# A change to a kernel

A Trainium2 kernel in raw Bass. Each change is traced through the code before it is run; then its result is given, and at the end why.

## The inputs

From the reference program:

~~~python
kernel_name = 'mk_adj_ffn_d1_adj_r2_2e9622'
_drawn_inputs = setup_inputs
def setup_inputs(seed: int=0):
    np.random.seed(seed)
    _w = jnp.asarray
    def _rec_inputs():
        import jax
        import jax.numpy as jnp
        _gk = jax.random.key(seed)
        x = -0.0005207 + 1.001 * jax.random.normal(jax.random.fold_in(_gk, 1), (64, 128, 128), jnp.float32)
        _w = (1.0 + jnp.arange(128, dtype=jnp.float32)) ** (-0.5)
        _w = _w / _w.mean()
        _pij = jnp.clip(0.0625 * _w[:, None] * _w[None, :], 0.0, 1.0)
        _a = jax.random.uniform(jax.random.fold_in(_gk, 2), (64, 128, 128)) < _pij
        adj = _a.astype(jnp.int32)
        return (x, adj)
    x, adj = _rec_inputs()
    def _L0_gnn_setup():
        import jax, jax.numpy as jnp
        import numpy as np
        ALPHA = 0.2
        NEG_INF = -9000000000000000.0
        key = jax.random.key(seed)
        k_h, k_adj, k_W, k_a = jax.random.split(key, 4)
        B, N, Din, Dout = (8, 512, 128, 128)
        h = jax.random.normal(k_h, (B, N, Din), dtype=jnp.float32)
        adj = jax.random.randint(k_adj, (B, N, N), 0, 2, dtype=jnp.int32)
        W = jax.random.normal(k_W, (Dout, Din), dtype=jnp.float32) * (1.0 / np.sqrt(Din))
        lim = np.float32(1.414 * np.sqrt(6.0 / (2 * Dout + 1)))
        a = jax.random.uniform(k_a, (2 * Dout, 1), dtype=jnp.float32, minval=-lim, maxval=lim)
        return {'h': h, 'adj': adj, 'W': W, 'a': a}
    _L0_gnn_all = _L0_gnn_setup()
    _L0_gnn_in = {k: v for k, v in _L0_gnn_all.items() if k in ('W', 'a')}
    del _L0_gnn_all
    def _L0_ffn_setup():
        import jax, jax.numpy as jnp
        import numpy as np
        D_MODEL = 128
        N_EXPERTS = 16
        HIDDEN = 256
        SCALE = 0.02
        key = jax.random.key(seed)
        ks = jax.random.split(key, 5)
        x = jax.random.normal(ks[0], (4, 4096, D_MODEL), dtype=jnp.float32)
        gate_w = jax.random.normal(ks[1], (D_MODEL, N_EXPERTS), dtype=jnp.float32) * SCALE
        gate_b = jnp.zeros((N_EXPERTS,), dtype=jnp.float32)
        w1 = jax.random.normal(ks[2], (N_EXPERTS, D_MODEL, HIDDEN), dtype=jnp.float32) * SCALE
        w2 = jax.random.normal(ks[3], (N_EXPERTS, D_MODEL, HIDDEN), dtype=jnp.float32) * SCALE
        w3 = jax.random.normal(ks[4], (N_EXPERTS, HIDDEN, D_MODEL), dtype=jnp.float32) * SCALE
        return {'x': x, 'gate_w': gate_w, 'gate_b': gate_b, 'w1': w1, 'w2': w2, 'w3': w3}
    _L0_ffn_all = _L0_ffn_setup()
    _L0_ffn_in = {k: v for k, v in _L0_ffn_all.items() if k in ('gate_w', 'gate_b', 'w1', 'w2', 'w3')}
    del _L0_ffn_all
    return {'x': x, 'adj': adj, 'L0_gnn_W': _L0_gnn_in['W'], 'L0_gnn_a': _L0_gnn_in['a'], 'L0_ffn_gate_w': _L0_ffn_in['gate_w'], 'L0_ffn_gate_b': _L0_ffn_in['gate_b'], 'L0_ffn_w1': _L0_ffn_in['w1'], 'L0_ffn_w2': _L0_ffn_in['w2'], 'L0_ffn_w3': _L0_ffn_in['w3']}
def setup_inputs(seed=0):
    import zlib
    import numpy as np
    out = dict(_drawn_inputs(seed))
    spreads = {'L0_ffn_gate_b': (0.0, 0.8)}
    factors = {'L0_ffn_gate_w': 8.0, 'L0_ffn_w1': 8.0, 'L0_ffn_w2': 8.0, 'L0_ffn_w3': 8.0}
    for name, (base, spread) in spreads.items():
        noise = np.random.default_rng([zlib.crc32(name.encode()), seed]).standard_normal(out[name].shape)
        drawn = base * np.exp(spread * noise) if base else spread * noise
        out[name] = jnp.asarray(drawn.astype(out[name].dtype))
    for name, factor in factors.items():
        out[name] = (out[name] * factor).astype(out[name].dtype)
    return out
~~~

## The kernel

This version passes the check below. Parts that the changes do not touch are left out, as marked.

~~~python
import concourse.bass as bass
from concourse import mybir
from contextlib import ExitStack
F32 = mybir.dt.float32
BF16 = mybir.dt.bfloat16
I32 = mybir.dt.int32
U32 = mybir.dt.uint32
ALU = mybir.AluOpType
ACT = mybir.ActivationFunctionType
AX = mybir.AxisListType
def gat_moe_kernel(nc: bass.Bass, x, adj, gnn_w, gnn_a, gate_w, gate_b, w1, w2, w3, out):
    NG, N, D = x.shape
    P = 128
    assert N == P and D == P
    GG = 4
    NI = NG // GG
    NE = gate_w.shape[1]
    HID = w1.shape[2]
    HC = HID // P
    SLOPE, EPS = 0.2, 1e-5
    MASKED = 9e15 / SLOPE
    NSEG = 2
    TS = NG // NSEG
    IS = NI // NSEG
    QT = 4
    NT = -(-(2 * TS + NE - 1) // QT) * QT
    QS = NT // QT
    NQ = NSEG * QS
    ZC = NT // IS
    assert ZC * IS == NT
    xs = [nc.dram_tensor(f"sorted_rows{s}", (NT * P, D), F32, kind="Internal").ap() for s in range(NSEG)]
    ys = [nc.dram_tensor(f"expert_rows{s}", (NT * P, D), F32, kind="Internal").ap() for s in range(NSEG)]
    ctx = ExitStack()
    with ctx:
        def sb(name, shape, dt=F32):
            return ctx.enter_context(nc.sbuf_tensor(name, shape, dt))
        def sem(name):
            return ctx.enter_context(nc.semaphore(name))
        X = sb("X", [P, NG, D])
        H2 = sb("H2", [P, NG, D])
        W12 = sb("W12", [P, NE * 2 * HID])
        W3 = sb("W3", [P, NE * HC * D])
        LG = sb("LG", [P, NG, NE])
        GATE = sb("GATE", [P, 2, NG])
        ROW = sb("ROW", [P, NSEG, 2, TS], U32)
        EID = sb("EID", [1, NSEG * NT], I32)
        ident = sb("ident", [P, P])
        before = sb("before", [P, P])
# ... lines 49 to 74 left out
        lr = sb("lr", [P, 2, GG * N])
# ... lines 76 to 78 left out
        prob = sb("prob", [P, 2, GG * N])
# ... lines 80 to 82 left out
        TE = TS * NE
# ... lines 84 to 94 left out
        r_t = sb("r_t", [P, 4, NE])
        r_row = sb("r_row", [P, 2, TS])
        r_idf = sb("r_idf", [1, NT])
        r_id = sb("r_id", [1, NT, NE - 1])
        xs_t = sb("xs_t", [P, 2, QT, D])
        xT = sb("xT", [P, 2, QT * P])
        sil = sb("sil", [P, 2, HID])
        hid = sb("hid", [P, 2, HID])
        hidT = sb("hidT", [P, 2, HID])
        yo = sb("yo", [P, 2, QT * D])
        got = hT[:].rearrange("p a (b k d) -> p (a b) k d", b=2, d=D)
        part = h[:, 0, :].rearrange("p (a d) -> p a d", d=D)
        res = h[:, 1, :].rearrange("p (a d) -> p a d", d=D)
        bank = [ctx.enter_context(nc.psum_tensor(f"bank{i}", [P, 512], F32)) for i in range(8)]
        loaded = [sem(f"loaded{i}") for i in range(2)]
        small_in = sem("small_in")
        weights_in = sem("weights_in")
        zeroed = [sem(f"zeroed{s}") for s in range(NSEG)]
        consts = sem("consts")
        const_steps = sem("const_steps")
# ... lines 115 to 128 left out
        r_chosen, r_counted, r_cnt, r_pos = sem("r_chosen"), sem("r_counted"), sem("r_cnt"), sem("r_pos")
        r_read = sem("r_read")
        rows_ready, eid_ready = sem("rows_ready"), sem("eid_ready")
        scattered = [sem(f"scattered{s}") for s in range(NSEG)]
        xs_in, xs_turned, xT_ready = sem("xs_in"), sem("xs_turned"), sem("xT_ready")
        up_done, silu_ready, hid_ready = sem("up_done"), sem("silu_ready"), sem("hid_ready")
        hid_turned, hidT_ready, down_done = sem("hid_turned"), sem("hidT_ready"), sem("down_done")
        yo_ready, y_stored = sem("yo_ready"), sem("y_stored")
        gathered = [sem(f"gathered{i}") for i in range(4)]
        part_ready, res_ready = sem("part_ready"), sem("res_ready")
        out_stored = [sem(f"out_stored{i}") for i in range(2)]
        block = ctx.enter_context(nc.Block())
        C0 = NQ - 1 - 2 * (TS // 4)
        def later(n, least):
            return not isinstance(n, int) or n >= least
        def phases(eng, iteration, route):
            def peeled(i):
                steps = {k: 0 <= i - k < NI for k in range(-1, 5)}
                iteration(i, i % 2, lambda k: steps[k])
            for i in range(6):
                peeled(i)
            with eng.Fori(0, (IS + 4 - 6) // 2) as r:
                i = r * 2 + 6
                iteration(i, 0)
                iteration(i + 1, 1)
            route(0)
            with eng.Fori(0, (NI - 2 - (IS + 4)) // 2) as r:
                i = r * 2 + (IS + 4)
                iteration(i, 0)
                iteration(i + 1, 1)
            for i in range(NI - 2, NI + 4):
                peeled(i)
            route(1)
        x_v = x.rearrange("g n d -> n g d")
        adj_v = adj.rearrange("g n m -> n g m")
        out_v = out.rearrange("g n d -> n g d")
        @block.sync
        def _(sp):
            def load_group(i, par):
                if later(i, 2):
                    sp.wait_ge(mask_ready, i - 1)
                    sp.wait_ge(bn1, i - 1)
                sp.dma_start(X[:, bass.ds(i * GG, GG), :], x_v[:, bass.ds(i * GG, GG), :]).then_inc(loaded[par], 16)
                sp.dma_start(adj_t[:, par, :].rearrange("p (g m) -> p g m", g=GG),
                             adj_v[:, bass.ds(i * GG, GG), :]).then_inc(loaded[par], 16)
            def zero_rows(s, c):
                sp.dma_start(xs[s][bass.ds(c * ZC * P, ZC * P), :].rearrange("(t p) n -> p t n", p=P),
                             zeros[:].rearrange("p (t n) -> p t n", n=D)).then_inc(zeroed[s], 16)
            def keep(k, par):
                sp.wait_ge(h2_ready, k + 1)
                sp.dma_start(H2[:, bass.ds(k * GG, GG), :],
                             h2[:, par, :].rearrange("p (g d) -> p g d", d=D)).then_inc(h2_kept[par], 16)
            w12 = W12[:].rearrange("p (e k h) -> p e k h", e=NE, k=2)
            def load_expert(e):
                for k, w in enumerate((w1, w2)):
                    sp.dma_start(w12[:, bass.ds(e, 1), k, :],
                                 w[bass.ds(e, 1), :, :].rearrange("e d h -> d e h")).then_inc(weights_in, 16)
                sp.dma_start(W3[:, bass.ds(e * (HC * D), HC * D)].rearrange("p (c o) -> p c o", c=HC),
                             w3[bass.ds(e, 1), :, :].rearrange("e (c p) o -> p (e c) o", p=P)).then_inc(weights_in, 16)
            load_group(0, 0)
            sp.dma_start(Wg[:], gnn_w).then_inc(small_in, 16)
            for k in range(2):
                sp.dma_start(a12[:, k:k + 1], gnn_a[k * D:(k + 1) * D, :]).then_inc(small_in, 16)
            sp.dma_start(gw[:], gate_w).then_inc(small_in, 16)
            sp.dma_start(gb[:], gate_b.rearrange("(o e) -> o e", o=1).broadcast_to([P, NE])).then_inc(small_in, 16)
            load_group(1, 1)
            sp.wait_ge(consts, 1)
            for c in range(4):
                load_group(c + 2, c % 2)
# ... lines 198 to 218 left out
            for k in range(NI - 5, NI):
                keep(k, k % 2)
            def load_quad(s, n, par):
                if later(n, 2):
                    sp.wait_ge(xs_turned, n - 1)
                if later(n, 1):
                    sp.wait_ge(xs_in, 16 * n)
                sp.dma_start(xs_t[:, par, :, :],
                             xs[s][bass.ds((n - s * QS) * QT * P, QT * P), :].rearrange("(t p) n -> p t n", p=P))\
                  .then_inc(xs_in, 16)
            def store_half(t, half):
                sp.wait_ge(res_ready, t + 2)
                sp.dma_start(out_v[:, bass.ds(t, 2), :], res[:, 2 * half:2 * half + 2, :]).then_inc(out_stored[half], 16)
            sp.wait_ge(scattered[0], 16 * 2 * TS)
            load_quad(0, 0, 0)
            load_quad(0, 1, 1)
            with sp.Fori(0, (QS - 1 - 1) // 2) as r:
                q = r * 2 + 1
                load_quad(0, q + 1, 0)
                load_quad(0, q + 2, 1)
            sp.wait_ge(scattered[1], 16 * 2 * TS)
            with sp.Fori(0, (C0 - (QS - 1)) // 2) as r:
                q = r * 2 + (QS - 1)
                load_quad(1, q + 1, 0)
                load_quad(1, q + 2, 1)
            with sp.Fori(0, (NQ - 1 - C0) // 2) as r:
                q = r * 2 + C0
                load_quad(1, q + 1, 0)
                load_quad(1, q + 2, 1)
                store_half(r * 4, 0)
                store_half(r * 4 + 2, 1)
            with sp.Fori(0, (NG - TS) // 4) as r:
                t = r * 4 + TS
                store_half(t, 0)
                store_half(t + 2, 1)
            for half in range(2):
                sp.wait_ge(out_stored[half], 16 * NG // 4)
        @block.tensor
        def _(pe):
            TH, TP, TH2, E, WH, HP, LO, RT = bank
            pe.wait_ge(small_in, 80)
            pe.wait_ge(const_steps, 9)
            pe.wait_ge(setup_v, 1)
            nc.tensor.transpose(TH[:, 0:P], Wg[:], ident[:])
            nc.tensor.matmul(TH[:, P:2 * P], Wg[:], a12b[:, 0, :], start=True, stop=True)
            nc.tensor.matmul(TH[:, 2 * P:3 * P], Wg[:], a12b[:, 1, :], start=True, stop=True).then_inc(setup_p, 1)
            pe.wait_ge(setup_v, 4)
            def turn(dst, src, last):
                for g in range(GG):
                    ins = nc.tensor.transpose(dst[:, g * P:(g + 1) * P], src(g), ident[:])
                ins.then_inc(last, 1)
            def iteration(i, par, has=lambda k: True):
                if has(2):
                    j = i - 2
# ... lines 273 to 276 left out
                if has(4):
# ... lines 278 to 281 left out
                    for g in range(GG):
                        ins = nc.tensor.matmul(LO[:, g * NE:(g + 1) * NE], h2T[:, g * N:(g + 1) * N], gw[:],
                                               start=True, stop=True)
                    ins.then_inc(logits_done, 1)
                if has(2):
                    pe.wait_ge(probT_ready, j + 1)
# ... lines 288 to 290 left out
                    for g in range(GG):
                        ins = nc.tensor.matmul(HP[:, g * D:(g + 1) * D], probT[:, g * N:(g + 1) * N],
                                               Wh[:, par, g * D:(g + 1) * D], start=True, stop=True)
                    ins.then_inc(att_done, 1)
                if has(0):
                    pe.wait_ge(h_ready, i + 1)
# ... lines 297 to 305 left out
                if has(0):
# ... lines 307 to 310 left out
                    for g in range(GG):
                        ins = nc.tensor.matmul(E[:, g * N:(g + 1) * N], hT[:, par, g * N:(g + 1) * N], src_w[:],
                                               start=False, stop=(g == GG - 1))
                    ins.then_inc(e_done, 1)
                    if later(i, 1):
                        pe.wait_ge(wh_ready, i)
                    for g in range(GG):
                        ins = nc.tensor.matmul(WH[:, g * D:(g + 1) * D], hT[:, par, g * N:(g + 1) * N], WgT[:],
                                               start=True, stop=True)
                    ins.then_inc(wh_done, 1)
            def route(s):
                pe.wait_ge(r_chosen, s + 1)
                tab = chosen[:].rearrange("p (t e) -> p t e", e=NE)
                for e in range(NE):
                    ins = nc.tensor.matmul(LO[0:TS, 64 + e:65 + e], tab[:, :, e], ones_bf[:, 0:1], start=True, stop=True)
                ins.then_inc(r_counted, 1)
                pe.wait_ge(r_cnt, 2 * s + 1)
                nc.tensor.matmul(LO[:, 128:128 + NE], ones_bf[0:TS, :], cnt[:], start=True, stop=True)
                pe.wait_ge(r_cnt, 2 * s + 2)
                nc.tensor.matmul(RT[:, 0:TE], before_bf[:], chosen[:], start=True, stop=False)
                nc.tensor.matmul(RT[:, 0:TE], ones_bf[0:TS, :], cnt_b[:], start=False, stop=True).then_inc(r_pos, 1)
                pe.wait_ge(r_read, s + 1)
            phases(pe, iteration, route)
            XP, H0, H1, T0, T1, O0, O1, _ = bank
            H, HT, O = (H0, H1), (T0, T1), (O0, O1)
            pe.wait_ge(weights_in, 48 * NE)
            pe.wait_ge(eid_ready, NSEG)
            pe.wait_ge(rows_ready, NSEG)
            def experts(q):
                _, values = nc.values_load_multi_w_load_instructions(
                    EID[0:1, bass.ds(q * QT, QT)], engines=(mybir.EngineType.PE,), min_val=0, max_val=NE - 1,
                    skip_runtime_bounds_check_because="a count over NE - 1 experts")
                return list(values)
            def turn_rows(q, par):
                pe.wait_ge(xs_in, 16 * (q + 1))
                if later(q, 1):
                    pe.wait_ge(xT_ready, q)
                turn(XP, lambda k: xs_t[:, par, k, :], xs_turned)
            def up(t, k, q, par, e):
                if k == 0:
                    pe.wait_ge(xT_ready, q + 1)
                if later(t, 2):
                    pe.wait_ge(hid_ready, t - 1)
                nc.tensor.matmul(H[k % 2][:, 0:2 * HID], xT[:, par, k * P:(k + 1) * P],
                                 W12[:, bass.ds(e * (2 * HID), 2 * HID)], start=True, stop=True).then_inc(up_done, 1)
            def down(t, k, q, par, e):
                pe.wait_ge(hidT_ready, t + 1)
                if k == 0 and later(q, 2):
                    pe.wait_ge(yo_ready, q - 1)
                for c in range(HC):
                    ins = nc.tensor.matmul(O[par][:, k * D:(k + 1) * D], hidT[:, k % 2, c * P:(c + 1) * P],
                                           W3[:, bass.ds(e * (HC * D) + c * D, D)], start=(c == 0), stop=(c == HC - 1))
                ins.then_inc(down_done, 1)
            def quad(q, par, e, e_last, last=False):
                for k in range(QT):
                    t = q * QT + k
                    if k < QT - 1:
                        up(t + 1, k + 1, q, par, e[k + 1])
                    elif not last:
                        up(t + 1, 0, q + 1, 1 - par, e_next[0])
                    if k == 0:
                        if e_last is not None:
                            down(t - 1, QT - 1, q - 1, 1 - par, e_last)
                        if not last:
                            e_next = experts(q + 1)
                    else:
                        down(t - 1, k - 1, q, par, e[k - 1])
                    if k == 1 and not last:
                        turn_rows(q + 1, 1 - par)
                    pe.wait_ge(hid_ready, t + 1)
                    if later(t, 2):
                        pe.wait_ge(hidT_ready, t - 1)
                    for c in range(HC):
                        ins = nc.tensor.transpose(HT[k % 2][:, c * P:(c + 1) * P], hid[:, k % 2, c * P:(c + 1) * P], ident[:])
                    ins.then_inc(hid_turned, 1)
                if last:
                    down(t, QT - 1, q, par, e[QT - 1])
                    return None, None
                return e_next, e[QT - 1]
            turn_rows(0, 0)
            e = experts(0)
            up(0, 0, 0, 0, e[0])
            e, e_last = quad(0, 0, e, None)
            e, e_last = quad(1, 1, e, e_last)
            quad(2, 0, e, e_last)
            with pe.Fori(0, (NQ - 1 - 3) // 2) as r:
                q = r * 2 + 3
                e_last = experts(q - 1)[QT - 1]
                e, e_last = quad(q, 1, experts(q), e_last)
                quad(q + 1, 0, e, e_last)
            quad(NQ - 1, 1, experts(NQ - 1), experts(NQ - 2)[QT - 1], last=True)
        @block.scalar
        def _(act):
            TH, TP, TH2, E, WH, HP, LO, RT = bank
            def iteration(i, par, has=lambda k: True):
                if has(2):
                    j = i - 2
# ... lines 408 to 411 left out
                if has(0):
                    act.wait_ge(loaded[par], 32 * (i // 2) + 32 if isinstance(i, int) else (i - par) * 16 + 32)
                    if later(i, 2):
                        act.wait_ge(em_ready, i - 1)
# ... lines 416 to 440 left out
                        act.wait_ge(att_done, i - 1)
                    nc.scalar.activation(Wh[:, par, :], WH[:], ACT.Copy).then_inc(wh_ready, 1)
            def route(s):
                act.wait_ge(r_diff, s + 1)
                nc.scalar.activation(r_e[:, 1, :], r_e[:, 0, :], ACT.Exp).then_inc(r_exp, 1)
            phases(act, iteration, route)
            XP, H0, H1, T0, T1, O0, O1, _ = bank
            H, O = (H0, H1), (O0, O1)
            def copy_rows(q, par):
                act.wait_ge(xs_turned, q + 1)
                if later(q, 2):
                    act.wait_ge(up_done, (q - 1) * QT)
                nc.scalar.activation(xT[:, par, :], XP[:], ACT.Copy).then_inc(xT_ready, 1)
            def silu(t, k):
                act.wait_ge(up_done, t + 1)
                if later(t, 2):
                    act.wait_ge(hid_ready, t - 1)
                nc.scalar.activation(sil[:, k % 2, :], H[k % 2][:, 0:HID], ACT.Silu).then_inc(silu_ready, 1)
            def copy_out(q, par):
                act.wait_ge(down_done, (q + 1) * QT)
                if later(q, 2):
                    act.wait_ge(y_stored, 16 * (q - 1))
                nc.scalar.activation(yo[:, par, :], O[par][:], ACT.Copy).then_inc(yo_ready, 1)
            def store_out(s, q, par):
                act.wait_ge(yo_ready, q + 1)
                if later(q, 1):
                    act.wait_ge(y_stored, 16 * q)
                act.dma_start(ys[s][bass.ds((q - s * QS) * QT * P, QT * P), :].rearrange("(t p) n -> p t n", p=P),
                              yo[:, par, :].rearrange("p (t n) -> p t n", n=D)).then_inc(y_stored, 16)
            def quad(q, par, s_prev, first=False, last=False):
                for k in range(QT):
                    if not (last and k == QT - 1):
                        silu(q * QT + k + 1, k + 1)
                    if k == 1 and not last:
                        copy_rows(q + 1, 1 - par)
                    if k == 2 and not first:
                        copy_out(q - 1, 1 - par)
                    if k == 3 and not first:
                        store_out(s_prev, q - 1, 1 - par)
            copy_rows(0, 0)
            silu(0, 0)
            quad(0, 0, 0, first=True)
            quad(1, 1, 0)
            quad(2, 0, 0)
            with act.Fori(0, (QS + 1 - 3) // 2) as r:
                q = r * 2 + 3
                quad(q, 1, 0)
                quad(q + 1, 0, 0)
            with act.Fori(0, (NQ - 1 - (QS + 1)) // 2) as r:
                q = r * 2 + (QS + 1)
                quad(q, 1, 1)
                quad(q + 1, 0, 1)
            quad(NQ - 1, 1, 1, last=True)
            copy_out(NQ - 1, 1)
            store_out(1, NQ - 1, 1)
        @block.vector
        def _(dve):
            TH, TP, TH2, E, WH, HP, LO, RT = bank
            V = nc.vector
            dve.wait_ge(small_in, 80)
            for k in range(2):
                ins = V.tensor_copy(a12b[:, k, :], a12[:, k:k + 1].broadcast_to([P, P]))
            ins.then_inc(setup_v, 1)
            dve.wait_ge(setup_p, 1)
            V.tensor_copy(WgT[:], TH[:, 0:P]).then_inc(setup_v, 1)
            V.tensor_copy(src_w[:], TH[:, P:2 * P]).then_inc(setup_v, 1)
            V.tensor_copy(dst_w[:], TH[:, 2 * P:3 * P]).then_inc(setup_v, 1)
            def carry():
                dve.wait_ge(const_steps, 10)
            def row(t, i, g):
                return t[:, bass.ds(i * GG + g, 1), :].rearrange("p a d -> p (a d)")
            def stats_of(i, batch_par, col, bn):
                for g in range(GG):
                    ins = V.bn_stats(stats[:, batch_par, col + g, :], row(X, i, g))
                ins.then_inc(bn, 1)
            def aggregate(batch_par, col, ag):
                for g in range(GG):
                    V.bn_aggr(mv[:, batch_par, col + g, :], stats[:, batch_par, col + g, :]).then_inc(ag, 1)
            def normalize(i, dst, col, batch_par):
                for g in range(GG):
                    ins = V.tensor_scalar(dst(g), row(X, i, g), mv[:, batch_par, col + g, 0:1],
                                          rstd[:, batch_par, col + g:col + g + 1], ALU.subtract, ALU.mult)
                return ins
            def first_stats(i, par):
                dve.wait_ge(loaded[par], 32 * (i // 2) + 32 if isinstance(i, int) else (i - par) * 16 + 32)
                return i
            def iteration(i, par, has=lambda k: True):
                if has(1):
                    j = i - 1
# ... lines 530 to 535 left out
                    if later(j, 2):
                        dve.wait_ge(exp_done, (j - 1) * GG)
                    V.scalar_tensor_tensor(lr[:, 1 - par, :], em[:], SLOPE, em[:], ALU.mult, ALU.max).then_inc(lr_ready, 1)
                    dve.wait_ge(lr_ready, j + 1)
                    V.tensor_reduce(neg_max[:, 1 - par, :], lr[:, 1 - par, :].rearrange("p (g m) -> p g m", m=N), AX.X, ALU.max,
                                    negate=True).then_inc(max_ready, 1)
                if has(0) or has(3):
                    dve.wait_ge(rstd_ready, i + 1)
# ... lines 544 to 547 left out
                if has(3):
                    k = i - 3
                    if later(k, 2):
                        dve.wait_ge(h2_turned, k - 1)
                        dve.wait_ge(h2_kept[1 - par], k // 2 * 16 if isinstance(k, int) else (k - (1 - par)) * 8)
                    normalize(k, lambda g: h2[:, 1 - par, g * D:(g + 1) * D], GG, 1 - par).then_inc(h2_ready, 1)
                if has(2):
# ... lines 555 to 561 left out
                if has(2):
                    dve.wait_ge(inv_ready, j + 1)
                    dve.wait_ge(att_done, j + 1)
                    for g in range(GG):
                        ins = V.scalar_tensor_tensor(row(X, j, g), HP[:, g * D:(g + 1) * D], row_inv[:, g:g + 1],
                                                     row(X, j, g), ALU.mult, ALU.add)
                    ins.then_inc(x2_ready, 1)
                    carry()
                    dve.wait_ge(x2_ready, j + 1)
# ... lines 571 to 586 left out
                if hi > lo:
                    if has(-1):
                        dve.wait_ge(ag1, (i + 2) * GG)
                    if has(2):
                        dve.wait_ge(ag2, (i - 1) * GG)
                    V.tensor_scalar(var_eps[:, par, lo:hi], mv[:, par, lo:hi, 1], EPS, None, ALU.add).then_inc(var_ready, 1)
            steps = [0]
            def link(ins):
                steps[0] += 1
                ins.then_inc(r_steps, 1)
                dve.wait_ge(r_steps, steps[0])
            def te(ap):
                return ap.rearrange("p (t e) -> p t e", e=NE)
            def route(s):
                def per_tile(ap):
                    return ap.rearrange("p (t o) -> p t o", o=1).broadcast_to([P, TS, NE])
                def per_expert(ap, n):
                    return ap.rearrange("p (o e) -> p o e", o=1).broadcast_to([P, n, NE])
                dve.wait_ge(logits_ready, (s + 1) * IS)
                logits = LG[:, s * TS:(s + 1) * TS, :]
                for c in range(2):
                    L = logits if c == 0 else te(r_l2[:])
                    link(V.tensor_reduce(r_m[:, c, :], L, AX.X, ALU.max))
                    link(V.tensor_tensor(te(r_a[:]), L, per_tile(r_m[:, c, :]), ALU.is_equal))
                    link(V.tensor_tensor(te(r_b[:]), te(r_a[:]), per_expert(e_rank[:], TS), ALU.mult))
                    link(V.tensor_reduce(r_m[:, 2 + c, :], te(r_b[:]), AX.X, ALU.max))
                    link(V.tensor_tensor(te(oh[:, c, :]), te(r_b[:]), per_tile(r_m[:, 2 + c, :]), ALU.is_equal))
                    if c == 0:
                        link(V.scalar_tensor_tensor(r_l2[:], oh[:, 0, :], -3e38,
                                                    logits.rearrange("p t e -> p (t e)"), ALU.mult, ALU.add))
                V.tensor_tensor(chosen[:], oh[:, 0, :], oh[:, 1, :], ALU.add).then_inc(r_chosen, 1)
                V.tensor_tensor(r_e[:, 0, :], r_m[:, 1, :], r_m[:, 0, :], ALU.subtract).then_inc(r_diff, 1)
                dve.wait_ge(r_counted, s + 1)
                V.tensor_copy(cnt[:], LO[0:TS, 64:64 + NE]).then_inc(r_cnt, 1)
                dve.wait_ge(r_cnt, 2 * s + 1)
                V.tensor_tensor(te(cnt_b[:]),
                                before[0:TS, 0:TS].rearrange("p (t o) -> p t o", o=1).broadcast_to([TS, TS, NE]),
                                cnt[:].rearrange("p (o e) -> p o e", o=1).broadcast_to([TS, TS, NE]), ALU.mult).then_inc(r_cnt, 1)
                gates = GATE[:, :, s * TS:(s + 1) * TS]
                dve.wait_ge(r_exp, s + 1)
                link(V.tensor_scalar(r_e[:, 2, :], r_e[:, 1, :], 1.0, None, ALU.add))
                link(V.reciprocal(gates[:, 0, :], r_e[:, 2, :]))
                link(V.tensor_tensor(gates[:, 1, :], r_e[:, 1, :], gates[:, 0, :], ALU.mult))
                dve.wait_ge(r_pos, s + 1)
                total = LO[:, 128:128 + NE]
                V.tensor_tensor(r_c[:], total.rearrange("p (e o) -> p e o", o=1).broadcast_to([P, NE, TS]),
                                     tile_rows[:].rearrange("p (o j) -> p o j", o=1).broadcast_to([P, NE, TS]), ALU.is_gt).then_inc(r_read, 1)
                dve.wait_ge(r_read, s + 1)
                link(V.tensor_reduce(r_t[:, 0, :], r_c[:], AX.X, ALU.add))
                link(V.tensor_tensor(r_ee[:], e_before[:], per_expert(r_t[:, 0, :], NE), ALU.mult))
                link(V.tensor_reduce(r_t[:, 1, :], r_ee[:], AX.X, ALU.add))
                link(V.tensor_scalar(r_t[:, 3, :], r_t[:, 1, :], float(P), None, ALU.mult))
                link(V.tensor_tensor(te(r_a[:]), te(RT[:, 0:TE]), per_expert(r_t[:, 3, :], TS), ALU.add))
                for c in range(2):
                    link(V.tensor_tensor(r_b[:], oh[:, c, :], r_a[:], ALU.mult))
                    link(V.tensor_reduce(r_row[:, c, :], te(r_b[:]), AX.X, ALU.add))
                link(V.tensor_tensor(r_t[:, 2, :], r_t[:, 1, :], r_t[:, 0, :], ALU.add))
                V.tensor_copy(ROW[:, s, :, :], r_row[:]).then_inc(rows_ready, 1)
                dve.wait_ge(rows_ready, s + 1)
                link(V.tensor_tensor(r_id[:], r_t[0:1, 2, 0:NE - 1].rearrange("p (o e) -> p o e", o=1).broadcast_to([1, NT, NE - 1]),
                                     tile_no[:].rearrange("p (j o) -> p j o", o=1).broadcast_to([1, NT, NE - 1]), ALU.is_le))
                link(V.tensor_reduce(r_idf[:], r_id[:], AX.X, ALU.add))
                V.tensor_copy(EID[0:1, s * NT:(s + 1) * NT], r_idf[:]).then_inc(eid_ready, 1)
            dve.wait_ge(const_steps, 10)
            first_stats(0, 0)
            stats_of(0, 1, 0, bn1)
            dve.wait_ge(bn1, 1)
            aggregate(1, 0, ag1)
            dve.wait_ge(ag1, GG)
            V.tensor_scalar(var_eps[:, 1, 0:GG], mv[:, 1, 0:GG, 1], EPS, None, ALU.add).then_inc(var_ready, 1)
            phases(dve, iteration, route)
            XP, H0, H1, T0, T1, O0, O1, _ = bank
            H, HT = (H0, H1), (T0, T1)
            def gate_hidden(t, k):
                dve.wait_ge(silu_ready, t + 1)
                if later(t, 2):
                    dve.wait_ge(hid_turned, t - 1)
                V.tensor_tensor(hid[:, k % 2, :], sil[:, k % 2, :], H[k % 2][:, HID:2 * HID], ALU.mult).then_inc(hid_ready, 1)
            def quad(q, last=False):
                for k in range(QT):
                    t = q * QT + k
                    dve.wait_ge(hid_turned, t + 1)
                    if later(t, 2):
                        dve.wait_ge(down_done, t - 1)
                    V.tensor_copy(hidT[:, k % 2, :], HT[k % 2][:, 0:HID]).then_inc(hidT_ready, 1)
                    if not (last and k == QT - 1):
                        gate_hidden(t + 1, k + 1)
            def combine(t, slot, first):
                dve.wait_ge(gathered[slot], t * 8 + (32 - 8 * slot))
                def weight(c):
                    return GATE[:, c, bass.ds(t, 1)]
                V.scalar_tensor_tensor(part[:, slot, :], got[:, slot, 0, :], weight(0),
                                       X[:, bass.ds(t, 1), :].rearrange("p a d -> p (a d)"), ALU.mult, ALU.add)\
                    .then_inc(part_ready, 1)
                if not first:
                    dve.wait_ge(out_stored[slot // 2], t * 4 - 4 * slot)
                dve.wait_ge(part_ready, t + 1)
                V.scalar_tensor_tensor(res[:, slot, :], got[:, slot, 1, :], weight(1), part[:, slot, :],
                                       ALU.mult, ALU.add).then_inc(res_ready, 1)
            gate_hidden(0, 0)
            for q in range(3):
                quad(q)
            with dve.Fori(0, (C0 - 3) // 2) as r:
                q = r * 2 + 3
                quad(q)
                quad(q + 1)
            def with_combine(q, t, first):
                quad(q)
                combine(t, 0, first)
                combine(t + 1, 1, first)
                quad(q + 1)
                combine(t + 2, 2, first)
                combine(t + 3, 3, first)
            with_combine(C0, 0, True)
            with dve.Fori(0, (NQ - 1 - (C0 + 2)) // 2) as r:
                q = r * 2 + (C0 + 2)
                with_combine(q, r * 4 + 4, False)
            quad(NQ - 1, last=True)
            with dve.Fori(0, (NG - TS) // 4) as r:
                t = r * 4 + TS
                for slot in range(4):
                    combine(t + slot, slot, False)
        @block.gpsimd
        def _(pool):
            g = nc.gpsimd
            g.memset(zeros[:], 0.0).then_inc(consts, 1)
            g.memset(half_neg[:], -0.5).then_inc(const_steps, 1)
            g.memset(ident[:], 0.0).then_inc(const_steps, 1)
            g.memset(before[:], 1.0).then_inc(const_steps, 1)
            g.memset(ones_bf[:], 1.0).then_inc(const_steps, 1)
            g.memset(e_before[:], 1.0).then_inc(const_steps, 1)
            pool.wait_ge(const_steps, 5)
            g.affine_select(out=ident[:], in_=ident[:], compare_op=ALU.not_equal, fill=1.0, base=0,
                            pattern=[[-1, P]], channel_multiplier=1).then_inc(const_steps, 1)
            g.affine_select(out=before[:], in_=before[:], compare_op=ALU.is_gt, fill=0.0, base=0,
# ... lines 722 to 727 left out
            g.iota(tile_rows[:], pattern=[[P, TS]], base=0, channel_multiplier=0, allow_small_or_imprecise_dtypes=True)
            g.iota(tile_no[:], pattern=[[1, NT]], base=0, channel_multiplier=0, allow_small_or_imprecise_dtypes=True).then_inc(const_steps, 1)
            def root(i):
                par = i % 2
                lo, hi = (0 if i + 1 < NI else GG), (2 * GG if i >= 2 else GG)
                pool.wait_ge(var_ready, i + 2)
                if i >= 1:
                    pool.wait_ge(h_ready, min(i, NI))
                if i >= 4:
                    pool.wait_ge(h2_ready, i - 3)
                g.tensor_tensor(rstd[:, par, lo:hi], var_eps[:, par, lo:hi], half_neg[:, lo:hi], ALU.pow).then_inc(rstd_ready, 1)
            def scatter(s, n):
                t, c = n // 2, n % 2
                pool.indirect_dma_start(xs[s], bass.IndirectOffsetOnAxis(ap=ROW[:, s, c, t:t + 1], axis=0),
                                        H2[:, s * TS + t, :], None).then_inc(scattered[s], 16)
            n = 0
            for i in range(-1, NI + 2):
# ... lines 745 to 762 left out
            for s in range(NSEG):
                pool.wait_ge(y_stored, 16 * QS * (s + 1))
                for t in range(TS):
                    n = s * TS + t
# ... lines 767 to 772 left out
_INS = ['x', 'adj', 'L0_gnn_W', 'L0_gnn_a', 'L0_ffn_gate_w', 'L0_ffn_gate_b', 'L0_ffn_w1', 'L0_ffn_w2', 'L0_ffn_w3']
_OUTS = [((64, 128, 128), 'float32')]
def kernel(**inputs):
# ... lines 776 to 781 left out
    for name in _INS:
        a = _np.ascontiguousarray(inputs[name])
        arrays[f"in_{name}_dram"] = a
        args.append(nc.dram_tensor(f"in_{name}_dram", a.shape, _mybir.dt.from_np(a.dtype), kind="ExternalInput").ap())
    for i, (shape, dtype) in enumerate(_OUTS):
        dt = _mybir.dt.from_np(_np.dtype(dtype))
        args.append(nc.dram_tensor(f"out_{i}_dram", shape, dt, kind="ExternalOutput").ap())
# ... lines 789 to 792 left out
~~~

## The check

Each version is built for the chip and then run in the instruction-level simulator with its race detector on. The run must end, and the outputs must be finite and agree with the reference within bounds. A version can fail by a data race, a semaphore race, a deadlock, NaN or inf, wrong values, a read of memory that it has not written, or a refusal by the build. The simulator fills memory that was never written with NaN and refuses most reads of bytes that still belong to an earlier tile.

## Change 1, to the kernel above

~~~diff
--- before.py
+++ after.py
@@ -98,10 +98,10 @@
         r_id = sb("r_id", [1, NT, NE - 1])
         xs_t = sb("xs_t", [P, 2, QT, D])
         xT = sb("xT", [P, 2, QT * P])
-        sil = sb("sil", [P, 2, HID])
-        hid = sb("hid", [P, 2, HID])
-        hidT = sb("hidT", [P, 2, HID])
-        yo = sb("yo", [P, 2, QT * D])
+        sil = sb("sil", [P, 2, HC * P])
+        w_t = sb("w_t", [P, QT, 2 * HID])
+        hidT = prob[:].rearrange("p a (k m) -> p (a k) m", m=HC * P)
+        yo = lr
         got = hT[:].rearrange("p a (b k d) -> p (a b) k d", b=2, d=D)
         part = h[:, 0, :].rearrange("p (a d) -> p a d", d=D)
         res = h[:, 1, :].rearrange("p (a d) -> p a d", d=D)
@@ -132,7 +132,8 @@
         scattered = [sem(f"scattered{s}") for s in range(NSEG)]
         xs_in, xs_turned, xT_ready = sem("xs_in"), sem("xs_turned"), sem("xT_ready")
         up_done, silu_ready, hid_ready = sem("up_done"), sem("silu_ready"), sem("hid_ready")
-        hid_turned, hidT_ready, down_done = sem("hid_turned"), sem("hidT_ready"), sem("down_done")
+        down_done = sem("down_done")
+        w_in = [sem(f"w_in{k}") for k in range(QT)]
         yo_ready, y_stored = sem("yo_ready"), sem("y_stored")
         gathered = [sem(f"gathered{i}") for i in range(4)]
         part_ready, res_ready = sem("part_ready"), sem("res_ready")
@@ -159,6 +160,11 @@
             for i in range(NI - 2, NI + 4):
                 peeled(i)
             route(1)
+        def experts(engine, q):
+            _, values = nc.values_load_multi_w_load_instructions(
+                EID[0:1, bass.ds(q * QT, QT)], engines=(engine,), min_val=0, max_val=NE - 1,
+                skip_runtime_bounds_check_because="a count over NE - 1 experts")
+            return list(values)
         x_v = x.rearrange("g n d -> n g d")
         adj_v = adj.rearrange("g n m -> n g m")
         out_v = out.rearrange("g n d -> n g d")
@@ -229,24 +235,39 @@
             def store_half(t, half):
                 sp.wait_ge(res_ready, t + 2)
                 sp.dma_start(out_v[:, bass.ds(t, 2), :], res[:, 2 * half:2 * half + 2, :]).then_inc(out_stored[half], 16)
+            def load_up(q):
+                for k, e in enumerate(experts(mybir.EngineType.SP, q)):
+                    if later(q, 1):
+                        sp.wait_ge(up_done, q * QT + k - (QT - 1))
+                    sp.dma_start(w_t[:, k, :], W12[:, bass.ds(e * (2 * HID), 2 * HID)]).then_inc(w_in[k], 16)
+            def loads(n, s, par):
+                load_quad(s, n + 2, par)
+                load_up(n + 1)
+            sp.wait_ge(weights_in, 48 * NE)
+            sp.wait_ge(eid_ready, 1)
+            load_up(0)
             sp.wait_ge(scattered[0], 16 * 2 * TS)
             load_quad(0, 0, 0)
             load_quad(0, 1, 1)
-            with sp.Fori(0, (QS - 1 - 1) // 2) as r:
-                q = r * 2 + 1
-                load_quad(0, q + 1, 0)
-                load_quad(0, q + 2, 1)
+            with sp.Fori(0, (QS - 2) // 2) as r:
+                n = r * 2
+                loads(n, 0, 0)
+                loads(n + 1, 0, 1)
+            sp.wait_ge(eid_ready, NSEG)
             sp.wait_ge(scattered[1], 16 * 2 * TS)
-            with sp.Fori(0, (C0 - (QS - 1)) // 2) as r:
-                q = r * 2 + (QS - 1)
-                load_quad(1, q + 1, 0)
-                load_quad(1, q + 2, 1)
-            with sp.Fori(0, (NQ - 1 - C0) // 2) as r:
-                q = r * 2 + C0
-                load_quad(1, q + 1, 0)
-                load_quad(1, q + 2, 1)
+            with sp.Fori(0, (C0 + 1 - (QS - 2)) // 2) as r:
+                n = r * 2 + (QS - 2)
+                loads(n, 1, 0)
+                loads(n + 1, 1, 1)
+            with sp.Fori(0, (NQ - 2 - (C0 + 1)) // 2) as r:
+                n = r * 2 + (C0 + 1)
+                loads(n, 1, 0)
+                loads(n + 1, 1, 1)
                 store_half(r * 4, 0)
                 store_half(r * 4 + 2, 1)
+            load_up(NQ - 1)
+            for half in range(2):
+                store_half(TS - 4 + 2 * half, half)
             with sp.Fori(0, (NG - TS) // 4) as r:
                 t = r * 4 + TS
                 store_half(t, 0)
@@ -331,74 +352,58 @@
                 nc.tensor.matmul(RT[:, 0:TE], ones_bf[0:TS, :], cnt_b[:], start=False, stop=True).then_inc(r_pos, 1)
                 pe.wait_ge(r_read, s + 1)
             phases(pe, iteration, route)
-            XP, H0, H1, T0, T1, O0, O1, _ = bank
-            H, HT, O = (H0, H1), (T0, T1), (O0, O1)
+            XP, H, O = bank[0], bank[1:5], bank[5:7]
             pe.wait_ge(weights_in, 48 * NE)
             pe.wait_ge(eid_ready, NSEG)
             pe.wait_ge(rows_ready, NSEG)
-            def experts(q):
-                _, values = nc.values_load_multi_w_load_instructions(
-                    EID[0:1, bass.ds(q * QT, QT)], engines=(mybir.EngineType.PE,), min_val=0, max_val=NE - 1,
-                    skip_runtime_bounds_check_because="a count over NE - 1 experts")
-                return list(values)
             def turn_rows(q, par):
                 pe.wait_ge(xs_in, 16 * (q + 1))
                 if later(q, 1):
                     pe.wait_ge(xT_ready, q)
                 turn(XP, lambda k: xs_t[:, par, k, :], xs_turned)
-            def up(t, k, q, par, e):
+            def up(q, par, k):
+                pe.wait_ge(w_in[k], 16 * (q + 1))
                 if k == 0:
                     pe.wait_ge(xT_ready, q + 1)
-                if later(t, 2):
-                    pe.wait_ge(hid_ready, t - 1)
-                nc.tensor.matmul(H[k % 2][:, 0:2 * HID], xT[:, par, k * P:(k + 1) * P],
-                                 W12[:, bass.ds(e * (2 * HID), 2 * HID)], start=True, stop=True).then_inc(up_done, 1)
-            def down(t, k, q, par, e):
-                pe.wait_ge(hidT_ready, t + 1)
+                if later(q, 1):
+                    pe.wait_ge(hid_ready, q * QT + k - (QT - 1))
+                for m in range(2 * HC):
+                    ins = nc.tensor.matmul(H[k][:, m * P:(m + 1) * P], w_t[:, k, m * P:(m + 1) * P],
+                                           xT[:, par, k * P:(k + 1) * P], start=True, stop=True)
+                ins.then_inc(up_done, 1)
+            def down(q, par, k, e):
+                pe.wait_ge(hid_ready, q * QT + k + 1)
                 if k == 0 and later(q, 2):
                     pe.wait_ge(yo_ready, q - 1)
                 for c in range(HC):
-                    ins = nc.tensor.matmul(O[par][:, k * D:(k + 1) * D], hidT[:, k % 2, c * P:(c + 1) * P],
+                    ins = nc.tensor.matmul(O[par][:, k * D:(k + 1) * D], hidT[:, k, c * P:(c + 1) * P],
                                            W3[:, bass.ds(e * (HC * D) + c * D, D)], start=(c == 0), stop=(c == HC - 1))
                 ins.then_inc(down_done, 1)
-            def quad(q, par, e, e_last, last=False):
+            def quad(q, par, e_last, e, last=False):
                 for k in range(QT):
-                    t = q * QT + k
-                    if k < QT - 1:
-                        up(t + 1, k + 1, q, par, e[k + 1])
-                    elif not last:
-                        up(t + 1, 0, q + 1, 1 - par, e_next[0])
-                    if k == 0:
-                        if e_last is not None:
-                            down(t - 1, QT - 1, q - 1, 1 - par, e_last)
-                        if not last:
-                            e_next = experts(q + 1)
-                    else:
-                        down(t - 1, k - 1, q, par, e[k - 1])
+                    up(q, par, k)
                     if k == 1 and not last:
                         turn_rows(q + 1, 1 - par)
-                    pe.wait_ge(hid_ready, t + 1)
-                    if later(t, 2):
-                        pe.wait_ge(hidT_ready, t - 1)
-                    for c in range(HC):
-                        ins = nc.tensor.transpose(HT[k % 2][:, c * P:(c + 1) * P], hid[:, k % 2, c * P:(c + 1) * P], ident[:])
-                    ins.then_inc(hid_turned, 1)
-                if last:
-                    down(t, QT - 1, q, par, e[QT - 1])
-                    return None, None
-                return e_next, e[QT - 1]
+                    if k >= 2:
+                        down(q, par, k - 2, e[k - 2])
+                    elif e_last is not None:
+                        down(q - 1, 1 - par, k + 2, e_last[k + 2])
+            def load_experts(q):
+                return experts(mybir.EngineType.PE, q)
             turn_rows(0, 0)
-            e = experts(0)
-            up(0, 0, 0, 0, e[0])
-            e, e_last = quad(0, 0, e, None)
-            e, e_last = quad(1, 1, e, e_last)
-            quad(2, 0, e, e_last)
+            e = [load_experts(q) for q in range(3)]
+            quad(0, 0, None, e[0])
+            quad(1, 1, e[0], e[1])
+            quad(2, 0, e[1], e[2])
             with pe.Fori(0, (NQ - 1 - 3) // 2) as r:
                 q = r * 2 + 3
-                e_last = experts(q - 1)[QT - 1]
-                e, e_last = quad(q, 1, experts(q), e_last)
-                quad(q + 1, 0, e, e_last)
-            quad(NQ - 1, 1, experts(NQ - 1), experts(NQ - 2)[QT - 1], last=True)
+                e = [load_experts(q - 1), load_experts(q)]
+                quad(q, 1, e[0], e[1])
+                quad(q + 1, 0, e[1], load_experts(q + 1))
+            e = [load_experts(NQ - 2), load_experts(NQ - 1)]
+            quad(NQ - 1, 1, e[0], e[1], last=True)
+            for k in (2, 3):
+                down(NQ - 1, 1, k, e[1][k])
         @block.scalar
         def _(act):
             TH, TP, TH2, E, WH, HP, LO, RT = bank
@@ -444,8 +449,7 @@
                 act.wait_ge(r_diff, s + 1)
                 nc.scalar.activation(r_e[:, 1, :], r_e[:, 0, :], ACT.Exp).then_inc(r_exp, 1)
             phases(act, iteration, route)
-            XP, H0, H1, T0, T1, O0, O1, _ = bank
-            H, O = (H0, H1), (O0, O1)
+            XP, H, O = bank[0], bank[1:5], bank[5:7]
             def copy_rows(q, par):
                 act.wait_ge(xs_turned, q + 1)
                 if later(q, 2):
@@ -455,7 +459,7 @@
                 act.wait_ge(up_done, t + 1)
                 if later(t, 2):
                     act.wait_ge(hid_ready, t - 1)
-                nc.scalar.activation(sil[:, k % 2, :], H[k % 2][:, 0:HID], ACT.Silu).then_inc(silu_ready, 1)
+                nc.scalar.activation(sil[:, k % 2, :], H[k][:, 0:HC * P], ACT.Silu).then_inc(silu_ready, 1)
             def copy_out(q, par):
                 act.wait_ge(down_done, (q + 1) * QT)
                 if later(q, 2):
@@ -469,8 +473,7 @@
                               yo[:, par, :].rearrange("p (t n) -> p t n", n=D)).then_inc(y_stored, 16)
             def quad(q, par, s_prev, first=False, last=False):
                 for k in range(QT):
-                    if not (last and k == QT - 1):
-                        silu(q * QT + k + 1, k + 1)
+                    silu(q * QT + k, k)
                     if k == 1 and not last:
                         copy_rows(q + 1, 1 - par)
                     if k == 2 and not first:
@@ -478,7 +481,6 @@
                     if k == 3 and not first:
                         store_out(s_prev, q - 1, 1 - par)
             copy_rows(0, 0)
-            silu(0, 0)
             quad(0, 0, 0, first=True)
             quad(1, 1, 0)
             quad(2, 0, 0)
@@ -655,22 +657,15 @@
             dve.wait_ge(ag1, GG)
             V.tensor_scalar(var_eps[:, 1, 0:GG], mv[:, 1, 0:GG, 1], EPS, None, ALU.add).then_inc(var_ready, 1)
             phases(dve, iteration, route)
-            XP, H0, H1, T0, T1, O0, O1, _ = bank
-            H, HT = (H0, H1), (T0, T1)
+            H = bank[1:5]
             def gate_hidden(t, k):
                 dve.wait_ge(silu_ready, t + 1)
-                if later(t, 2):
-                    dve.wait_ge(hid_turned, t - 1)
-                V.tensor_tensor(hid[:, k % 2, :], sil[:, k % 2, :], H[k % 2][:, HID:2 * HID], ALU.mult).then_inc(hid_ready, 1)
-            def quad(q, last=False):
+                if later(t, QT):
+                    dve.wait_ge(down_done, t - (QT - 1))
+                V.tensor_tensor(hidT[:, k, :], sil[:, k % 2, :], H[k][:, HC * P:2 * HC * P], ALU.mult).then_inc(hid_ready, 1)
+            def quad(q):
                 for k in range(QT):
-                    t = q * QT + k
-                    dve.wait_ge(hid_turned, t + 1)
-                    if later(t, 2):
-                        dve.wait_ge(down_done, t - 1)
-                    V.tensor_copy(hidT[:, k % 2, :], HT[k % 2][:, 0:HID]).then_inc(hidT_ready, 1)
-                    if not (last and k == QT - 1):
-                        gate_hidden(t + 1, k + 1)
+                    gate_hidden(q * QT + k, k)
             def combine(t, slot, first):
                 dve.wait_ge(gathered[slot], t * 8 + (32 - 8 * slot))
                 def weight(c):
@@ -683,7 +678,6 @@
                 dve.wait_ge(part_ready, t + 1)
                 V.scalar_tensor_tensor(res[:, slot, :], got[:, slot, 1, :], weight(1), part[:, slot, :],
                                        ALU.mult, ALU.add).then_inc(res_ready, 1)
-            gate_hidden(0, 0)
             for q in range(3):
                 quad(q)
             with dve.Fori(0, (C0 - 3) // 2) as r:
@@ -701,7 +695,7 @@
             with dve.Fori(0, (NQ - 1 - (C0 + 2)) // 2) as r:
                 q = r * 2 + (C0 + 2)
                 with_combine(q, r * 4 + 4, False)
-            quad(NQ - 1, last=True)
+            quad(NQ - 1)
             with dve.Fori(0, (NG - TS) // 4) as r:
                 t = r * 4 + TS
                 for slot in range(4):
~~~

### Trace

1. The diff in order.
- Buffers: `hid`, `hidT` and `yo` go. `w_t` [P,4,512] is new, `hidT` becomes a [P,4,256] view of `prob`, and `yo` is `lr`.
- Semaphores: `hid_turned` and `hidT_ready` go; `w_in[0..3]` are new.
- `experts` becomes shared and takes an engine.
- SP: `load_up` copies an expert's W12 slice into `w_t[:, k]`; loops are re-cut and two `store_half` calls peeled.
- PE: `H` is banks 1 to 4; `up` has weights stationary, four matmuls per tile; `down` trails by two tiles; the transposes go.
- ACT: `silu` reads `H[k]` and no longer runs one tile ahead.
- DVE: `gate_hidden` writes `hidT` directly; the copy goes.

2. Constants: NG=64, NI=16, NE=16, HID=256, HC=2, TS=32, NT=80, QS=20, NQ=40, C0=39-16=23. Space per partition: `w_t` adds 4*512*4 = 8192 bytes. Removed are `hid` 2048, `hidT` 2048 and `yo` 4096, also 8192. `sil` is unchanged, so the total is equal.

3. Is the new product right? `up` gives lhsT.T @ rhs with lhsT = `w_t[:, k, m*P:(m+1)*P]` (D by 128 hidden) and rhs = `xT` (D by 128 rows). The result is hidden on partitions, rows on columns. W12 per expert is w1 at 0:256 and w2 at 256:512, so m=0,1 fill columns 0:256 and m=2,3 fill 256:512. `silu` takes 0:256 and the gate takes 256:512. `hidT[:, k, c*P:...]` then holds chunk c as [hidden, rows], which is the lhsT that `down` needs against `W3[:, e*256+c*128, D]`. The four `start=True` matmuls share a bank, but each is complete alone; the Trainium skill's PSUM page says `first_mm` clears bits, not data. Values agree.

4. Do banks 3 and 4 still have phase-one readers when `up(0,0,2)` and `up(0,0,3)` write them? PE passes `pe.wait_ge(rows_ready, NSEG)`. The second increment follows DVE's last iteration and its reads of LO and RT in `route(1)`, and DVE there passed `r_exp` 2, which ACT raises after its last iteration. Both queues are strict FIFO on the PSUM page, so all old readers are finished.

5. Aliases. `prob` is F32, 2*512 elements, viewed as 4*256. The first DVE write to it waits `silu_ready` 1, behind `up_done` 1, behind PE's phase-one work and, through `rows_ready`, ACT's. `lr` is [P,2,512], the old `yo` shape; `copy_out(0)` waits `down_done` 4, later still. Lines 76 to 94 are partly left out, so other views of these two buffers cannot be ruled out from print; the printed uses are all ordered.

6. Slot reuse, tile t = 4q+k.
- `H[k]`: `up` waits `hid_ready` 4q+k-3, exactly tile (q-1,k) gated. For q=1, k=0 that is 1. Its gate waited on `silu_ready`, so the ACT read is finished too; the ACT and DVE reads of one bank are ordered by `silu_ready`.
- `hidT[:, k]`: the gate waits `down_done` t-3. At t=4 that is 1. PE issues downs as (q-1,2), (q-1,3), (q,0), (q,1), so the count is in tile order.
- `sil[k%2]`: `silu` waits `hid_ready` t-1, tile t-2.
- `xT`: `copy_rows(q+1)` waits `up_done` 4q, all ups of q-1.
- `O[par]`: `down(q,0)` waits `yo_ready` q-1, quad q-2 copied.
- `yo`: `copy_out` still waits `y_stored`.

7. `w_t` and `w_in`. `load_up(q)` waits `up_done` 4q+k-3, the last reader of slot k, which itself waited `w_in[k]` 16q. Could two DMAs on one `w_in[k]` overlap, the hazard the Trainium skill's DMA page describes? No: the next is issued only after a matmul that waited for the previous full count. The sources are covered by `weights_in` 768 = 3*16*16, and `EID` by `eid_ready` 1, then NSEG before `load_up(19)` onward. `load_up(1..18)` uses only segment 0 entries.

8. SP trips. Loop one: 9 trips, n=0..17, quads 2..19, ups 1..18. Loop two: (24-18)/2=3, n=18..23, quads 20..25, ups 19..24. Loop three: (38-24)/2=7, n=24..37, quads 26..39, ups 25..38, stores 0..27. Then `load_up(39)`, stores 28..31, then 32..63. Each half gets 7+1+8=16 stores, matching `16 * NG // 4` = 256. Parities stay even-first.

9. Deadlock at the start? SP issues `load_up(0)` after `eid_ready` 1, then quads 0 and 1. PE turns quad 0, does `up(0,0,0)`, `up(0,0,1)`, then turns quad 1, already requested. `loads(0)` needs `xs_turned` 1, then `up_done` 1..4. ACT takes tiles 0 and 1 before `copy_rows(1)`, for which `xs_turned` 2 comes after `up(0,0,1)`. PE's `down(0,0,0)` needs tile 0 gated, which is available. This closes.

10. Deadlock with combines? SP's first trip of loop three ends `load_up(26)` at `up_done` 104, meaning `up(25,.,3)`. Before that PE needs tile (25,0) for `down(25,.,0)`. DVE's order is quad 23, combines 0,1, quad 24, combines 2,3 (no `out_stored` wait), quad 25, then combine 4. Quad 25 gates (25,0) before combine 4 waits `out_stored[0]` 16, so SP reaches `store_half(0)`.
Middle trip: `load_up(28)` needs `up(27,.,3)`, hence tile (27,0), gated before combine 8 waits 32.
Last: `load_up(38)` needs `up_done` 152, hence (37,0), gated before combine 28 waits 112; seven stores meet that. `load_up(39)` needs (38,0), gated after combines 28 and 29, and the stores that those two wait for (`out_stored[0]` 112) were issued by trip 6. No cycle.

11. PE and ACT tails. Loop q=3..38 is 18 trips; `quad(39)` is last, then `down` for k=2,3 brings `down_done` to 160, which `copy_out(39)` awaits. `e_last[k+2]` uses quad q-1's values, reloaded by `load_experts(q - 1)`. Pool's `y_stored` 320 and 640 are still met by 40 stores. Pool's gather lines are left out and unchanged.

12. Legality: `w_t` is filled by an SBUF-to-SBUF DMA, [P,512] both sides, stepping partitions in dim 0 only. The gate takes one PSUM input. PE's loop holds 12 expert values, and SP's eight; register limits are not stated by the Trainium skill.

13. No fault was found. The riskiest new access is the `w_t[:, k, :]` overwrite, closed by `sp.wait_ge(up_done, q * QT + k - (QT - 1))`; next is the SP queue carrying both loads and stores, closed by step 10. The version is expected to pass, with residual doubt over unseen lines and register allocation.

Verdict before the run: it passes the check (chance of passing: 84 in 100).

### Result

The version passed the check.

## Why change 1 passed

A near version was refused by the build:

~~~text
AssertionError: ran out of SBUF while allocating tensor yo (dt.float32[128, 2, 512]); need 4096B, have 928B (base=228416, top=229344)
  line 783, in kernel: gat_moe_kernel(nc, *args)
  line 104, in gat_moe_kernel: yo = sb("yo", [P, 2, QT * D])
  line 36, in sb: return ctx.enter_context(nc.sbuf_tensor(name, shape, dt))
~~~

From that version to this one:

~~~diff
--- before.py
+++ after.py
@@ -102,5 +102,5 @@
         w_t = sb("w_t", [P, QT, 2 * HID])
         hidT = prob[:].rearrange("p a (k m) -> p (a k) m", m=HC * P)
-        yo = sb("yo", [P, 2, QT * D])
+        yo = lr
         got = hT[:].rearrange("p a (b k d) -> p (a b) k d", b=2, d=D)
         part = h[:, 0, :].rearrange("p (a d) -> p a d", d=D)
~~~

The tightest place is SBUF space. `w_t` is [128, 4, 512] in F32, 8192 bytes per partition. It fits only because `hid` (2048), `hidT` (2048) and `yo` (4096) no longer have allocations: `hidT` views `prob`, and `yo = lr` closes the sum.

The near version kept `yo = sb("yo", [P, 2, QT * D])`. The message reports 4096 bytes needed and 928 left (229344 - 228416), so the build refused it. With `yo = lr` the same point ends at 228416 and no later SBUF tensor is printed. The deciding rule, the top of 229344, comes from the message; the Trainium skill's SBUF page gives about 208 KiB usable after the descriptor scratch.

The alias must also be sound. `lr` is [P, 2, GG * N] and `yo` was [P, 2, QT * D]; both are 2 x 512 F32. Its first new write, in `copy_out(0, 0)`, waits `down_done` 4. PE issues no expert work before `pe.wait_ge(rows_ready, NSEG)`, which DVE raises the second time after its last iteration, so DVE's reads of `lr` are over. Any ACT reads stand before ACT's `r_exp` 2, which DVE passed before that `rows_ready`; `down_done` 4 carries this back to ACT. Reuse inside `yo` keeps `act.wait_ge(y_stored, 16 * (q - 1))`. The simulator pass settles nothing about the chip.

The trace in hindsight. The forecast was right. Step 2 decided the space question: 8192 bytes added against 2048 + 2048 + 4096 removed, with `yo` as `lr` part of that sum. Step 5 then closed the alias by shape and by `down_done` 4. Step 5 rested partly on left-out lines for other views and readers of `lr` and `prob`; step 11 left Pool's gather lines to unseen code. The run settles, for the builder and simulator, the register doubt in step 12 and the queue order in steps 9 and 10.

To carry over. When a change adds a large SBUF buffer and pays for it by aliasing old ones, add up the bytes of every allocation added and dropped, then check that each alias fits within the old buffer and that the old reads and writes of its bytes are ordered before the first new write.
